# A change to a kernel

A Trainium2 kernel in raw Bass. Each change is traced through the code before it is run; then its result is given, and at the end why.

## The inputs

From the reference program:

~~~python
kernel_name = 'mk_prb_d1_jaxref_r4_5be171'
~~~

The reference program's inputs, by name, type and shape:

~~~text
L0_attn_x: float32 [8, 512, 256]
L0_attn_WQ: float32 [256, 256]
L0_attn_WK: float32 [256, 256]
L0_attn_WV: float32 [256, 256]
L0_attn_WO: float32 [256, 256]
L0_ffn_Wq: float32 [16, 256, 64]
L0_ffn_Wk: float32 [16, 256, 64]
L0_ffn_Wv: float32 [16, 8, 256, 64]
L0_ffn_Wo: float32 [16, 8, 64, 256]
L0_ffn_Wsel_v: float32 [16, 8, 256]
L0_ffn_Wsel_o: float32 [16, 8, 256]
L0_ffn_ln1_g: float32 [256]
L0_ffn_ln1_b: float32 [256]
L0_ffn_ln2_g: float32 [256]
L0_ffn_ln2_b: float32 [256]
L0_ffn_W1: float32 [256, 1024]
L0_ffn_b1: float32 [1024]
L0_ffn_W2: float32 [1024, 256]
L0_ffn_b2: float32 [256]
~~~

## The kernel

This version passes the check below. Parts that the changes do not touch are left out, as marked.

~~~python
from contextlib import ExitStack
import concourse.bass as bass
from concourse import mybir
B, S, D = 8, 512, 256
H = 16
CA = D // H
P, E = 64, 8
F = 1024
NROT = 32
HALF = NROT // 2
EPS = 1e-5
NP = 128
TT = S // NP
KC = D // NP
FC = F // NP
HP = H // 2
# ... lines 17 to 19 left out
STK = 6 * CA
STRIP = 2 * CA
BIG = 1e30
SIG_ONE = 17.4
PAIRS = B * HP
SLOTS = 8
UNITS = 2 * SLOTS
PRO, FIRST, INNER, LAST, TAIL = range(5)
BEHIND = ("R", "AT", "AC", "ON", "U", "UH", "UL", "J", "YA")
AHEAD = ("P", "V", "QK", "ST", "QH", "QL", "SO", "RP", "RS", "PA", "PB", "VN", "SQ", "SK")
PE_FILL = [[("R", 0), ("AT", 0), ("AC", 0)],
# ... lines 31 to 33 left out
           [("J", 3), ("V", 4), ("J", 4)],
           [("V", 5), ("J", 5), ("QK", 0), ("QK", 1)],
           [("J", 6), ("V", 6)],
           [("ST", 0), ("ST", 1), ("V", 7), ("J", 7)]]
# ... lines 38 to 45 left out
DVE_FILL = [[("ON", 0), ("U", 0), ("U", 1)],
            [("U", 2)],
            [("V", 0), ("U", 3), ("V", 1)],
            [("V", 2), ("U", 4), ("V", 3)],
            [("U", 5), ("V", 4), ("U", 6)],
            [("V", 5), ("U", 7), ("QL", 0), ("QL", 1)],
            [("V", 6), ("RECIP", 0)],
            [("V", 7), ("YA", 0)]]
# ... lines 54 to 62 left out
def present(kind, job):
    if job[0] in BEHIND:
        return kind in (INNER, LAST, TAIL)
    if job[0] in AHEAD:
        return kind in (PRO, FIRST, INNER)
    return kind in (FIRST, INNER, LAST)
# ... lines 69 to 75 stand in the diff
W_BASE[LAST] = W_BASE[INNER]
W_BASE[TAIL] = W_BASE[LAST] + len(W_JOBS[LAST])
def w_at(kind, it, job):
    i = W_BASE[kind] + W_JOBS[kind].index(job)
    return i % 2, it * (NW // 2) + i // 2, it * NW + i
def t_jobs(kind, bank):
    out = []
    for s in range(SLOTS):
        for j in fill(kind, PE_FILL, s):
            if (j[0] == "R" and bank == 0) or j == ("ST", bank):
                out.append(j)
        if kind in (FIRST, INNER, LAST):
# ... lines 88 to 92 left out
for i in range(2):
    T_BASE[PRO, i] = 0
    T_BASE[FIRST, i] = len(T_JOBS[PRO, i])
    T_BASE[INNER, i] = T_BASE[LAST, i] = T_BASE[FIRST, i] + len(T_JOBS[FIRST, i]) - NT[i]
    T_BASE[TAIL, i] = T_BASE[LAST, i] + len(T_JOBS[LAST, i])
def t_at(kind, it, bank, job):
    return it * NT[bank] + T_BASE[kind, bank] + T_JOBS[kind, bank].index(job)
def build(nc, x, wqk, wv, wo, wsel, w_out, w1, w2, b1, rows, ident, ident_h, mask, rope, rank, out):
    f32, bf16, f32r = mybir.dt.float32, mybir.dt.bfloat16, mybir.dt.float32r
    ALU, ACT, AX = mybir.AluOpType, mybir.ActivationFunctionType, mybir.AxisListType
# ... lines 103 to 105 left out
    gv_d = nc.dram_tensor("gv_d", (HP, B, NP, TT * 2 * E), f32).ap()
    go_d = nc.dram_tensor("go_d", (B, HP, 2, E, S), f32).ap()
    a_d = nc.dram_tensor("a_d", (B, HP, 2, CA, S), f32).ap()
    den_d = nc.dram_tensor("den_d", (B, HP, 2, S), f32).ap()
    rden_d = nc.dram_tensor("rden_d", (B, H, S), f32).ap()
    with ExitStack() as ctx:
        def sb(name, shape, dt=f32):
            return ctx.enter_context(nc.sbuf_tensor(name, shape, dt))
        def sem(name):
            return ctx.enter_context(nc.semaphore(name))
        ident_sb = sb("ident_sb", [NP, NP])
# ... lines 117 to 134 left out
        go = sb("go", [NP, E, S])
# ... lines 136 to 166 left out
        best = sb("best", [NP, TT, 2 * H])
        rest = rot[:, 0].rearrange("q t g c -> q g t c")
        pe8 = pt_e[:].rearrange("q j t s -> q (j t) s")
        pc8 = pt_c[:].rearrange("q j t s -> q (j t) s")
        def rows_view(ap):
            return ap.rearrange("q a (c n) -> q (a c) n", n=D)
# ... lines 173 to 179 stand in the diff
        goT_out = pe8[:, 6]
        wsel_sb = vm[:, 0].rearrange("q (k n) -> q k n", k=KC)
        w1_sb = go[:, 0:4].rearrange("q (k a) s -> q k (a s)", k=KC)
        w2_sb = go[:, 4:8].rearrange("q a (c n) -> q (a c) n", n=D)
        hT = pe8
        x_c = x_sb
        s1 = [rows_view(probs[:, 0]), rows_view(pc8[:, 4:6])]
        s1T = probs[:, 1]
        acc = rows_view(pc8[:, 6:8])
# ... lines 189 to 194 left out
        bank = [ctx.enter_context(nc.psum_tensor(f"bank{i}", [NP, S], f32)) for i in range(8)]
        ybank = bank[0:2]
        sbank = bank[2:4]
        tbank = bank[4:6]
        wbank = bank[6:8]
# ... lines 200 to 205 left out
        wq_split = sem("wq_split")
        wv_split = [sem("wv_split0"), sem("wv_split1")]
        wo_split = [sem("wo_split0"), sem("wo_split1")]
        norm_step = sem("norm_step")
# ... lines 210 to 217 stand in the diff
        gates_ready = sem("gates_ready")
        xs_out = sem("xs_out")
        gv_stored = sem("gv_stored")
        go_stored = sem("go_stored")
# ... lines 222 to 256 left out
        resid_ready = sem("resid_ready")
        fin_step = sem("fin_step")
        fin_ready = sem("fin_ready")
# ... lines 260 to 265 stand in the diff
            return 2 * b + 2 if b < B - 1 else 2 * b + 1
        block = ctx.enter_context(nc.Block())
        @block.sync
        def _(sp):
            for dst, src in ((ident_sb[:], ident), (ident_hb[:], ident_h), (mask_sb[:], mask), (rope_sb[:], rope),
                             (rank_sb[:], rank), (b1_sb[:], b1), (wsel_sb, wsel)):
                sp.dma_start(dst, src).then_inc(consts_in, 16)
# ... lines 273 to 282 left out
            load_wq(0)
            for j in range(2):
                load_wv(0, j)
# ... lines 286 to 297 stand in the diff
                if b > 0:
                    store_gates(b - 1)
                if b == 1:
# ... lines 301 to 310 stand in the diff
                sp.dma_start(gv[:].rearrange("q t j e -> q (t j e)"), gv_d[bass.ds(p, 1), bass.ds(b, 1)].rearrange("o r q c -> (o r q) c")).then_inc(gv_in, 16)
            def load_go(p, b, half):
                es = slice(half * E // 2, (half + 1) * E // 2)
                for j in range(2):
                    sp.dma_start(go[j * P:(j + 1) * P, es, :], go_d[bass.ds(b, 1), bass.ds(p, 1), j, es, :].rearrange("o r e s -> (o r) e s").to_broadcast([P, E // 2, S])).then_inc(go_in[half], 16)
# ... lines 316 to 321 left out
            def v_full(kind, it, i):
                sp.wait_ge(w_full, w_at(kind, it, ("V", i))[2] + 1)
            def v_gated(kind, it):
                at, prior, _ = w_at(kind, it, ("V", 7))
                sp.wait_ge(w_free[at], prior + 1)
            def body(p, b, kind, before=None, after=None, weights=False, more=False):
# ... lines 328 to 334 left out
                if before is not None:
                    store_a(*before, kind, it)
                    sp.wait_ge(u_ready, it * E - E // 2)
# ... lines 338 to 342 left out
                if after is not None:
                    v_full(kind, it, 3)
                    load_x(after[1], 0)
                if before is not None:
                    sp.wait_ge(u_ready, it * E)
                load_go(p, b, 1)
                if after is not None:
                    v_full(kind, it, 7)
                    load_x(after[1], 1)
                    v_gated(kind, it)
# ... lines 353 to 359 stand in the diff
            v_gated(PRO, 0)
            load_gv(0, 1)
            def middle(p):
# ... lines 363 to 370 left out
            with sp.Fori(1, HP - 1) as p:
# ... lines 372 to 374 left out
            body(HP - 1, 0, INNER, before=(HP - 2, B - 1), after=(HP - 1, 2))
            middle(HP - 1)
            body(HP - 1, B - 2, INNER, before=(HP - 1, B - 3))
            body(HP - 1, B - 1, LAST, before=(HP - 1, B - 2))
# ... lines 379 to 383 left out
            store_a(HP - 1, B - 1, TAIL, PAIRS - 1)
# ... lines 385 to 387 left out
            sp.wait_ge(wo_split[1], HP)
            sp.dma_start(den_all, den_d.rearrange("b p j s -> (b p j) s")).then_inc(den_in, 16)
            sp.wait_ge(u_ready, E * PAIRS)
            sp.dma_start(w1_sb, w1).then_inc(c_in, 16)
            sp.dma_start(w2_sb, w2).then_inc(c_in, 16)
            def load_aT(b):
                for k in range(KC):
                    sp.dma_start(aT[:, k], a_d[b, k * HP // 2:(k + 1) * HP // 2].rearrange("p j c s -> (p j c) s")).then_inc(aT_in, 16)
                    sp.dma_start(rden_b[:, k], rden_d[b, k * HP:(k + 1) * HP].unsqueeze(1).to_broadcast([HP, CA, S])).then_inc(aT_in, 16)
# ... lines 397 to 399 left out
            sp.wait_ge(o_done, E * PAIRS)
# ... lines 401 to 412 left out
        def _(pool):
# ... lines 414 to 418 left out
            def halves(high, low, src, zeros, step, done):
                nc.gpsimd.tensor_tensor(high, src, zeros, ALU.add).then_inc(wsplit_step, 1)
# ... lines 421 to 430 left out
            def split_wo(p, j):
                pool.wait_ge(st_in[j], 32 * p + 32)
                es = slice(j * E // 2, (j + 1) * E // 2)
                halves(wo_h[:, es].rearrange("q (a e) d -> q a (e d)", a=2), wo_l[:, es].rearrange("q (a e) d -> q a (e d)", a=2),
                       st[:, j].rearrange("q (a n) -> q a n", a=2),
                       zero_hb[:, None, :].to_broadcast([NP, 2, S]), 5 * p + 4 + j, wo_split[j])
            def split_x(b):
# ... lines 438 to 447 stand in the diff
                n = it + 1 if kind != PRO else 0
                def step(k):
                    pool.wait_ge(pool_step, n * 5 + k)
# ... lines 451 to 462 left out
                def do(job):
                    name, e = job
                    if name == "VC":
# ... lines 466 to 468 left out
                        nc.gpsimd.tensor_tensor(v_sb[:].rearrange("q t j c -> q (t j c)"), v_next[:].rearrange("q t j c -> q (t j c)"), zero_hb[:], ALU.add).then_inc(vc_ready, 1)
                    elif name == "VA":
# ... lines 471 to 473 left out
                        nc.gpsimd.tensor_tensor(va[:, :, :, 0:CA], va_next[:], zero_hb[:, 0:TT * 2 * CA].rearrange("q (t j c) -> q t j c", t=TT, j=2), ALU.add).then_inc(vc_ready, 1)
                    elif name == "UL":
                        of = it - 1 if kind != TAIL else it
                        pool.wait_ge(uh_done, of * E + e + 1)
                        nc.gpsimd.tensor_tensor(u_l[:, e % 2], uf[:, e % 2], u_h.bitcast(f32)[:, e % 2], ALU.subtract).then_inc(ul_done, 1)
                    elif name == "RD":
# ... lines 480 to 482 left out
                        nc.gpsimd.tensor_tensor(rden_w[:].rearrange("q t j c -> q (t j) c"), rden[:].rearrange("q t j -> q (t j)").unsqueeze(2).to_broadcast([NP, TT * 2, P]),
                                                zero_hb[:].rearrange("q (t c) -> q t c", c=P), ALU.add).then_inc(rden_wide, 1)
                    elif name == "RP":
# ... lines 486 to 491 left out
                        nc.gpsimd.tensor_tensor(rot[:, 3], c, cos, ALU.mult).then_inc(pool_step, 1)
                    elif name == "RS":
                        step(1)
                        nc.gpsimd.tensor_tensor(a, rot[:, 0], rot[:, 1], ALU.subtract)
                        nc.gpsimd.tensor_tensor(c, rot[:, 2], rot[:, 3], ALU.add).then_inc(rope_ready, 1)
                    elif name == "PA":
                        nc.gpsimd.tensor_tensor(part[:, :, :, 0, :], src, zeros, ALU.add).then_inc(pool_step, 1)
                        step(2)
                        nc.gpsimd.tensor_tensor(rest, src, part[:, :, :, 0, :], ALU.subtract).then_inc(pool_step, 1)
                    elif name == "PB":
                        step(3)
                        nc.gpsimd.tensor_tensor(part[:, :, :, 1, :], rest, zeros, ALU.add).then_inc(pool_step, 1)
# ... lines 504 to 507 left out
                    elif name == "SQ":
                        step(5)
                        nc.gpsimd.tensor_tensor(sq[:, :, 0:3, :], pq[:, :, 0:1, :].to_broadcast([NP, 2 * TT, 3, CA]),
                                                zero_hb[:, 0:6 * TT * CA].rearrange("q (g s c) -> q g s c", s=3, c=CA), ALU.add)
# ... lines 512 to 517 left out
                for s in range(SLOTS):
                    for job in fill(kind, POOL_FILL, s):
                        do(job)
                    if wv_next and s == SLOTS - 2:
                        split_wq(p + 1)
                    if wo_now and s == SLOTS - 2:
                        pool.wait_ge(o_done, (it - 1) * E + E // 2)
                        split_wo(p, 0)
                if wo_now:
                    pool.wait_ge(o_done, it * E)
                    split_wo(p, 1)
                if wv_next:
                    for j in range(2):
# ... lines 531 to 536 stand in the diff
            body(INNER, B - 2, 0, wv_next=True)
            body(INNER, B - 1)
            with pool.Fori(1, HP - 1) as p:
                body(INNER, p * B, p, wo_now=True)
# ... lines 541 to 544 left out
            body(INNER, PAIRS - B, HP - 1, wo_now=True)
# ... lines 546 to 548 left out
            body(TAIL, PAIRS - 1)
            pool.wait_ge(c_in, 64)
            for b in range(B):
                pool.wait_ge(acc_ready, b + 1)
                nc.gpsimd.tensor_tensor(acc, acc, rows_sb[:, 2:3, :].to_broadcast([NP, TT, D]), ALU.mult).then_inc(fin_step, 1)
                pool.wait_ge(fin_step, 2 * b + 1)
                nc.gpsimd.tensor_tensor(acc, acc, rows_sb[:, 3:4, :].to_broadcast([NP, TT, D]), ALU.add).then_inc(fin_step, 1)
# ... lines 556 to 559 left out
                nc.gpsimd.tensor_tensor(fin, acc, x_c[b % 2], ALU.add).then_inc(fin_ready, 1)
        @block.tensor
        def _(pe):
            pe.wait_ge(consts_in, 7 * 16)
            pe.wait_ge(zeroed, 3)
            def turn_in(b):
# ... lines 566 to 578 stand in the diff
                    for t in (2 * i, 2 * i + 1):
                        for k in range(KC):
                            mm = nc.tensor.matmul(bank[2 + i][:, (t % 2) * D:(t % 2 + 1) * D], y_sb[:, b, k, t * NP:(t + 1) * NP], wsel_sb[:, k, :], start=k == 0, stop=k == KC - 1)
# ... lines 582 to 599 stand in the diff
                for lh, ll, rh, rl in chunks:
                    for lhs, rhs in ((lh, rh), (lh, rl), (ll, rh)):
                        n += 1
                        last = nc.tensor.matmul(out, lhs, rhs, start=n == 1, stop=n == 3 * len(chunks))
                return last
            def scores(s, n, first=False):
# ... lines 606 to 609 left out
                if s % 2 == 0:
                    for i, (q, k) in enumerate(((q_h, k_h), (q_h, k_l), (q_l, k_h))):
                        for j in range(2):
                            rows_j = slice(j * P, (j + 1) * P)
                            mm = nc.tensor.matmul(sbank[j][:], q[rows_j, qs], k[rows_j, :], start=i == 0, stop=i == 2)
                            if i == 2:
                                mm.then_inc(s_full, 1)
# ... lines 617 to 620 left out
            def body(kind, it):
                n = it + 1 if kind != PRO else 0
                of = it if kind == TAIL else it - 1
                def w_bank(job):
                    at, prior, _ = w_at(kind, it, job)
                    if kind != PRO or W_JOBS[PRO].index(job) > 1:
                        pe.wait_ge(w_free[at], prior)
                    return wbank[at]
                def t_bank(i, job):
                    if kind != PRO:
                        pe.wait_ge(t_free[i], t_at(kind, it, i, job))
                    return tbank[i]
                def turn(s):
                    for j in range(2):
                        o = t_bank(j, ("turn", s))
                        pe.wait_ge(exp_done, it * UNITS + 2 * s + j + 1)
                        for c in range(TT if s % 2 == 0 else s // 2 + 1):
                            mm = nc.tensor.transpose(o[:, c * NP:(c + 1) * NP], probs[:, s % 2, j, c * NP:(c + 1) * NP], ident_sb[:])
                        mm.then_inc(t_full[j], 1)
# ... lines 640 to 654 left out
                def turn_heads(i):
                    o = w_bank(("QK", i))
                    pe.wait_ge(rope_ready, n + 1)
                    for t in range(TT):
                        mm = nc.tensor.transpose(o[:, t * NP:(t + 1) * NP], raw[:, t, i * NP:(i + 1) * NP], ident_sb[:])
                    mm.then_inc(w_full, 1)
                def turn_stack(i):
                    o = t_bank(i, ("ST", i))
                    pe.wait_ge(stack_ready, n + 1)
                    for g in range(2):
                        for t in range(TT):
                            mm = nc.tensor.transpose(o.bitcast(bf16)[0:STK, (g * TT + t) * NP:(g * TT + t + 1) * NP],
                                                     stack[:, 2 * i + g, t].rearrange("q s c -> q (s c)"), ident_hb[:])
                    mm.then_inc(t_full[i], 1)
                def turn_rden():
                    o = t_bank(0, ("R", 0))
                    pe.wait_ge(rden_wide, of + 1)
                    for t in range(TT):
                        mm = nc.tensor.transpose(o[:, t * NP:(t + 1) * NP], rden_w[:, t].rearrange("q j c -> q (j c)"), ident_sb[:])
                    mm.then_inc(t_full[0], 1)
# ... lines 675 to 680 left out
                def attend():
# ... lines 682 to 684 left out
                    for k in range(TT):
                        for j in range(2):
                            mm = nc.tensor.matmul(o[j * P:(j + 1) * P, :], v_sb[:, k, j, :], pt_e[:, j, k, :], start=k == 0, stop=k == TT - 1)
                    mm.then_inc(w_full, 1)
                def attend_causal():
# ... lines 690 to 692 left out
                    for k in range(TT):
                        for j in range(2):
                            mm = nc.tensor.matmul(o[j * STRIP:(j + 1) * STRIP, k * NP:S], va[:, k, j, :], pt_c[:, j, k, k * NP:S], start=k == 0, stop=k == TT - 1,
                                                  skip_group_check=True)
                    mm.then_inc(w_full, 1)
                def mix(e):
                    pe.wait_ge(uh_done, of * E + e + 1)
                    pe.wait_ge(ul_done, of * E + e + 1)
# ... lines 701 to 704 left out
                    for i in range(KC):
                        c = slice(i * NP, (i + 1) * NP)
                        for k, (w, u) in enumerate(((wo_h, u_h), (wo_h, u_l), (wo_l, u_h))):
                            mm = nc.tensor.matmul(ybank[i][:], w[:, e, c], u[:, e % 2], start=e == 0 and k == 0, stop=e == E - 1 and k == 2,
                                                  skip_group_check=True)
                    mm.then_inc(o_done, 1)
                def do(job):
                    name, i = job
                    if name == "P":
                        project(i)
                    elif name == "V":
                        values(i)
                    elif name == "QK":
                        turn_heads(i)
                    elif name == "ST":
                        turn_stack(i)
                    elif name == "R":
                        turn_rden()
                    elif name == "AT":
                        attend()
                    elif name == "AC":
                        attend_causal()
                    else:
                        mix(i)
                def heads_ready():
                    for i in range(2):
                        at, prior, _ = w_at(kind, it, ("QK", i))
                        pe.wait_ge(w_free[at], prior + 1)
                    pe.wait_ge(qk_high, 2 * n + 2)
                def stack_turned():
                    for i in range(2):
                        if kind == FIRST:
                            pe.wait_ge(t_free[i], t_at(PRO, 0, i, ("ST", i)) + 1)
                        elif kind == INNER or kind == LAST:
                            pe.wait_ge(t_free[i], t_at(INNER, it, i, ("ST", i)) + 1 - NT[i])
                if kind in (PRO, TAIL):
# ... lines 741 to 746 stand in the diff
                for s in range(SLOTS):
                    if s == 0:
                        stack_turned()
                    if s < SLOTS - 1:
                        scores(s + 1, it)
                    elif kind != LAST:
                        heads_ready()
                        scores(0, n)
                    for job in fill(kind, PE_FILL, s):
# ... lines 756 to 761 stand in the diff
            body(LAST, PAIRS - 1)
            body(TAIL, PAIRS - 1)
            pe.wait_ge(y_free, PAIRS + 1)
            pe.wait_ge(exp_done, PAIRS * UNITS)
            for i in range(2):
                at, prior, _ = w_at(TAIL, PAIRS - 1, (("AT", "AC")[i], 0))
# ... lines 768 to 770 left out
            pe.wait_ge(t_free[0], t_at(TAIL, PAIRS - 1, 0, ("R", 0)) + 1)
# ... lines 772 to 775 left out
            def turn_y(b):
                for i in range(2):
                    o = c_bank(f"y{i}", b)
                    for t in (2 * i, 2 * i + 1):
                        for k in range(KC):
                            mm = nc.tensor.transpose(o[:, (t % 2) * D + k * NP:(t % 2) * D + (k + 1) * NP], y_sb[:, b, k, t * NP:(t + 1) * NP], ident_sb[:])
                    mm.then_inc(c_full[f"y{i}"], 1)
            def turn_s1(b):
                pe.wait_ge(s1_ready, b + 1)
                for k in range(KC):
                    o = c_bank(f"w{k}", s1T_at(b))
                    for t in range(TT):
                        mm = nc.tensor.transpose(o[:, t * NP:(t + 1) * NP], s1[b % 2][:, t, k * NP:(k + 1) * NP], ident_sb[:])
                    mm.then_inc(c_full[f"w{k}"], 1)
            def hidden(b, f):
# ... lines 791 to 794 left out
                for k in range(KC):
                    mm = nc.tensor.matmul(o[:], w1_sb[:, k, f * NP:(f + 1) * NP], s1T[:, k, :], start=k == 0, stop=k == KC - 1)
                mm.then_inc(c_full[f"f{f % 2}"], 1)
            def rows_of(name, at, lhs, w, chunks):
                for i in range(2):
                    o = c_bank(f"{name}{i}", at)
                    for t in (2 * i, 2 * i + 1):
                        for k in range(chunks):
                            mm = nc.tensor.matmul(o[:, (t % 2) * D:(t % 2 + 1) * D], lhs[:, k, t * NP:(t + 1) * NP], w[:, k, :], start=k == 0, stop=k == chunks - 1)
                    mm.then_inc(c_full[f"{name}{i}"], 1)
# ... lines 805 to 820 left out
        def _(act):
            act.wait_ge(consts_in, 7 * 16)
            nc.scalar.activation(primer[:, 0:1], ident_sb[0:1, 0:1], ACT.Copy).then_inc(a_stored, 16)
            def roots(n):
                act.wait_ge(var_ready, n + 1)
                nc.scalar.activation(root[:], var[:], ACT.Sqrt).then_inc(root_ready, 1)
            def turned_in(b):
# ... lines 828 to 861 stand in the diff
                    act.wait_ge(nmax_ready, n * UNITS + 2 * s + j + 1)
                    kw = {"accum_out": den[:, qt, j:j + 1]} if s % 2 == 0 else {}
                    nc.scalar.activation(probs[:, s % 2, j, 0:w], sbank[j][:, 0:w], ACT.Exp, bias=nmax[:, 2 * s + j:2 * s + j + 1], **kw).then_inc(exp_done, 1)
            def body(kind, it):
                n = it + 1 if kind != PRO else 0
                of = it if kind == TAIL else it - 1
                def turned(s):
                    qt = s // 2
                    m = TT if s % 2 == 0 else qt + 1
                    dst = pt_e if s % 2 == 0 else pt_c
                    for j in range(2):
                        act.wait_ge(t_full[j], t_at(kind, it, j, ("turn", s)) + 1)
                        nc.scalar.activation(dst[:, j, 0:m, qt * NP:(qt + 1) * NP], tbank[j][:, 0:m * NP].rearrange("q (c m) -> q c m", m=NP),
                                             ACT.Copy).then_inc(t_free[j], 1)
# ... lines 876 to 879 left out
                def do(job):
                    name, i = job
                    if name == "P":
                        o, free = w_filled(job)
                        if i == 0 and kind != PRO:
                            act.wait_ge(stack_ready, n)
                        nc.scalar.activation(raw[:, i, :], o[:, 0:NPROJ], ACT.Copy).then_inc(free, 1)
                    elif name == "QH":
                        o, _ = w_filled(("QK", i))
                        nc.scalar.activation((q_h, k_h)[i][:], o[:], ACT.Copy, scale=(P ** -0.5, 1.0)[i]).then_inc(qk_high, 1)
                    elif name == "SO":
                        act.wait_ge(t_full[i], t_at(kind, it, i, ("ST", i)) + 1)
                        nc.scalar.activation(stackT[:, 2 * i:2 * i + 2, :], tbank[i].bitcast(bf16)[0:STK, :].rearrange("q (g s) -> q g s", g=2),
                                             ACT.Copy, scale=(CA ** -0.5, 1.0)[i]).then_inc(t_free[i], 1)
                    elif name == "AT":
                        o, free = w_filled(job)
                        nc.scalar.activation(oo[:, 0], o[:], ACT.Copy).then_inc(free, 1)
                    elif name == "AC":
                        o, free = w_filled(job)
                        act.wait_ge(a_stored, 64 * of + 16)
                        nc.scalar.activation(a_out[:], o[0:2 * STRIP, :], ACT.Copy).then_inc(free, 1)
                    else:
                        act.wait_ge(u_ready, of * E + i + 1)
                        act.wait_ge(o_done, of * E + i - 1) if kind == TAIL or i > 1 else None
                        nc.scalar.activation(u_h[:, i % 2], uf[:, i % 2], ACT.Copy).then_inc(uh_done, 1)
                if kind in (PRO, TAIL):
# ... lines 906 to 911 stand in the diff
                    if s < SLOTS - 1:
                        exps(s + 1, it)
                    elif kind != LAST:
                        exps(0, n)
                    for job in fill(kind, ACT_FILL, s):
# ... lines 917 to 922 stand in the diff
            body(LAST, PAIRS - 1)
            body(TAIL, PAIRS - 1)
            def s1_out(b):
                for k in range(KC):
                    act.wait_ge(c_full[f"w{k}"], s1T_at(b) + 1)
                    nc.scalar.activation(s1T[:, k, :], cbank[f"w{k}"][:], ACT.Copy).then_inc(c_free[f"w{k}"], 1)
# ... lines 929 to 942 left out
        def _(dve):
# ... lines 944 to 947 left out
            def made(ins):
                nonlocal nb
                nb += 1
                ins.then_inc(norm_step, 1)
                dve.wait_ge(norm_step, nb)
            def normalize(dst, src, n):
                for t in range(TT):
                    last = nc.vector.bn_stats(stats[:, t, :], src(t))
                made(last)
                for t in range(TT):
                    last = nc.vector.bn_aggr(mv[:, t, :], stats[:, t, :])
                made(last)
                nc.vector.tensor_scalar(var[:], mv[:, :, 1], EPS, None, ALU.add).then_inc(var_ready, 1)
                dve.wait_ge(root_ready, n + 1)
                made(nc.vector.reciprocal(rstd[:], root[:]))
                made(nc.vector.tensor_tensor(root[:], var[:], rstd[:], ALU.mult))
                made(nc.vector.tensor_tensor(root[:], root[:], rstd[:], ALU.mult))
                made(nc.vector.tensor_scalar(root[:], root[:], -0.5, 1.5, ALU.mult, ALU.add))
                made(nc.vector.tensor_tensor(rstd[:], rstd[:], root[:], ALU.mult))
                for t in range(TT):
                    last = nc.vector.tensor_scalar(dst[:, t, :], src(t), mv[:, t, 0:1], rstd[:, t:t + 1], ALU.subtract, ALU.mult)
                return last
# ... lines 970 to 1008 stand in the diff
                for j in range(2):
                    dve.wait_ge(s_full, n * UNITS + 2 * s + j + 1)
                    nc.vector.tensor_reduce(nmax[:, 2 * s + j:2 * s + j + 1], sbank[j][:, 0:w], AX.X, ALU.max, negate=True).then_inc(nmax_ready, 1)
            def body(kind, it):
                n = it + 1 if kind != PRO else 0
                of = it if kind == TAIL else it - 1
# ... lines 1015 to 1018 left out
                def v_gate(i):
                    j, t = V_ORDER[i]
                    o, free, count = w_filled(("V", i))
                    if i == 0:
                        dve.wait_ge(gv_in, 16 * n + 16)
                        if kind != PRO:
                            dve.wait_ge(vc_ready, 2 * n)
                    g = gv[:, t, j:j + 1, :].to_broadcast([NP, P, E])
                    m = vm[:, i % 2].rearrange("q (c e) -> q c e", e=E)
                    nc.vector.tensor_tensor(m, o[:].rearrange("q (c e) -> q c e", e=E), g, ALU.mult).then_inc(free, 1)
                    dve.wait_ge(free, count)
                    nc.vector.tensor_reduce(v_next[:, t, j, :], m, AX.X, ALU.add).then_inc(v_ready, 1)
                def do(job):
                    name, i = job
                    if name == "V":
                        v_gate(i)
                    elif name == "QL":
                        o, free, _ = w_filled(("QK", i))
                        dve.wait_ge(qk_high, 2 * n + i + 1)
                        if i == 0:
                            last = nc.vector.scalar_tensor_tensor(q_l[:], o[:], P ** -0.5, q_h.bitcast(f32)[:], ALU.mult, ALU.subtract)
                        else:
                            last = nc.vector.tensor_tensor(k_l[:], o[:], k_h.bitcast(f32)[:], ALU.subtract)
                        last.then_inc(free, 1)
                    elif name == "RECIP":
                        dve.wait_ge(exp_done, it * UNITS + 14)
                        if kind != FIRST:
                            dve.wait_ge(rden_wide, it)
                        nc.vector.reciprocal(rden[:].rearrange("q t j -> q (t j)"), den[:].rearrange("q t j -> q (t j)")).then_inc(rden_ready, 1)
                    elif name == "ON":
                        _, free, count = w_filled(("AT", 0))
                        dve.wait_ge(free, count)
                        r = t_at(kind, it, 0, ("R", 0)) + 1
                        dve.wait_ge(t_full[0], r)
                        nc.vector.tensor_tensor(oo[:, 1], oo[:, 0], tbank[0][:], ALU.mult).then_inc(t_free[0], 1)
                        dve.wait_ge(t_free[0], r)
                    elif name == "U":
                        if i % 4 == 0:
                            dve.wait_ge(go_in[i // 4], 32 * of + 32)
                        if i > 1 or kind == TAIL:
                            dve.wait_ge(ul_done, of * E + i - 1)
                        nc.vector.tensor_tensor(uf[:, i % 2], oo[:, 1], go[:, i], ALU.mult).then_inc(u_ready, 1)
                    else:
                        dve.wait_ge(o_done, of * E + E)
                        b = (it + 7) & 7 if kind == INNER else of % B
                        for k in range(KC):
# ... lines 1065 to 1075 stand in the diff
                        row_max(s + 1, it)
                    elif kind != LAST:
                        row_max(0, n)
                    for job in fill(kind, DVE_FILL, s):
                        do(job)
            body(PRO, 0)
# ... lines 1082 to 1085 left out
            body(TAIL, PAIRS - 1)
            def row(i):
                return rows_sb[:, i:i + 1, :].to_broadcast([NP, TT, D])
            def first_norm(b, n):
# ... lines 1090 to 1093 left out
                last = normalize(s1[b % 2], lambda t: cbank[f"y{t // 2}"][:, (t % 2) * D:(t % 2 + 1) * D], n)
                made(last)
                for i in range(2):
                    nc.vector.memset(primer[:, 3 + i:4 + i], 0.0).then_inc(c_free[f"y{i}"], 1)
                made(nc.vector.tensor_tensor(s1[b % 2], s1[b % 2], row(0), ALU.mult))
                nc.vector.tensor_tensor(s1[b % 2], s1[b % 2], row(1), ALU.add).then_inc(s1_ready, 1)
            def with_bias(b):
# ... lines 1101 to 1103 left out
                made(nc.vector.tensor_tensor(s1[b % 2], s1[b % 2], row(4), ALU.add))
# ... lines 1105 to 1108 left out
            for b in range(B):
# ... lines 1110 to 1113 left out
                nc.vector.tensor_tensor(aT[:], aT[:], rden_b[:], ALU.mult).then_inc(aT_ready, 1)
# ... lines 1115 to 1122 left out
                for i in range(2):
                    dve.wait_ge(c_full[f"w{i}"], wo_at(b) + 1)
                    last = nc.vector.tensor_tensor(x_c[b % 2][:, 2 * i:2 * i + 2, :], cbank[f"w{i}"][:].rearrange("q (t d) -> q t d", t=2), x_c[b % 2][:, 2 * i:2 * i + 2, :], ALU.add)
                    last.then_inc(c_free[f"w{i}"], 1)
# ... lines 1127 to 1168 left out
~~~

## The check

Each version is built for the chip and then run in the instruction-level simulator with its race detector on. The run must end, and the outputs must be finite and agree with the reference within bounds. A version can fail by a data race, a semaphore race, a deadlock, NaN or inf, wrong values, a read of memory that it has not written, or a refusal by the build. The simulator fills memory that was never written with NaN and refuses most reads of bytes that still belong to an earlier tile. The race detector takes semaphore waits and drains, with what follows from them, as order. Queue order serves between TensorE's matmuls and transposes, except in the row-tile case below; on another engine it does not order a compute instruction's write after an earlier compute instruction's read, whatever the distance. It also counts as data races, when nothing orders them, two engines on one PSUM bank and 32-partition quadrant, reads included; two matmuls from different row tiles of one tiling mode into one bank and quadrant; and two Pool instructions in which different Q7 cores both read or both write the same 16 partitions, the cores being counted from each operand's start partition. A wait on an engine's compute instruction covers its earlier compute instructions. Most reads of SBUF or PSUM bytes last written under another tensor's name are refused, padding included.

## Change 1, to the kernel above

~~~diff
--- before.py
+++ after.py
@@ -69,7 +69,8 @@
 def fill(kind, table, s):
     return [j for j in table[s] if present(kind, j)]
 def fills(kind, table):
-    return [j for s in range(SLOTS) for j in fill(kind, table, s)]
+    jobs = [j for s in range(SLOTS) for j in fill(kind, table, s)]
+    return sorted(jobs, key=lambda j: j[0] in ("QK", "ST")) if kind == PRO else jobs
 W_JOBS = {k: [j for j in fills(k, PE_FILL) if j[0] in ("AT", "AC", "P", "V", "QK")] for k in range(5)}
 NW = len(W_JOBS[INNER])
 W_BASE = {PRO: 0, FIRST: len(W_JOBS[PRO]), INNER: len(W_JOBS[PRO]) + len(W_JOBS[FIRST]) - NW}
@@ -173,7 +174,7 @@
         x_sb = [rows_view(pc8[:, 2 * i:2 * i + 2]) for i in range(2)]
         xn = [rows_view(pc8[:, 4 + 2 * i:6 + 2 * i]) for i in range(2)]
         logit = [rows_view(go[:, 2 * i:2 * i + 2]) for i in range(2)]
-        sig, level = rows_view(go[:, 4:6]), rows_view(go[:, 6:8])
+        sig = [rows_view(go[:, 4 + 2 * i:6 + 2 * i]) for i in range(2)]
         pick, two = rows_view(pe8[:, 0:2]), rows_view(pe8[:, 2:4])
         gv_out = pe8[:, 4].rearrange("q (p t n) -> q p t n", p=HP, t=TT)
         go_out = pe8[:, 5].rearrange("q (t n) -> q t n", t=TT)
@@ -210,8 +211,11 @@
         xn_ready = sem("xn_ready")
         var_ready = sem("var_ready")
         root_ready = sem("root_ready")
-        a_full = [sem(f"a_full{i}") for i in range(5)]
-        a_free = [sem(f"a_free{i}") for i in range(5)]
+        a_full = [sem(f"a_full{i}") for i in range(4)]
+        a_free = [sem(f"a_free{i}") for i in range(4)]
+        clip_ready = sem("clip_ready")
+        chosen = sem("chosen")
+        gate_step = sem("gate_step")
         xh_ready = sem("xh_ready")
         xl_ready = sem("xl_ready")
         sig_ready = sem("sig_ready")
@@ -260,6 +264,10 @@
         out_stored = sem("out_stored")
         cbank = {"w0": bank[6], "w1": bank[7], "y0": bank[2], "y1": bank[3],
                  "f0": bank[4], "f1": bank[5], "z0": bank[0], "z1": bank[1]}
+        def turn_at(k, b):
+            return max(0, 2 * b - 1) if k == 1 else b
+        def gates_at(b):
+            return 2 * b + 2 if b < B - 1 else 2 * b + 1
         def s1T_at(b):
             return max(0, 2 * b - 1)
         def wo_at(b):
@@ -286,12 +294,11 @@
             def store_gates(b):
                 sp.wait_ge(gates_ready, b + 1)
                 sp.dma_start(gv_d[:, b].rearrange("p q c -> q p c"), gv_out.rearrange("q p t n -> q p (t n)")).then_inc(gv_stored, 16)
-                sp.wait_ge(a_free[4], b + 1)
+                sp.wait_ge(a_free[1], gates_at(b) + 1)
                 sp.dma_start(go_d[b].rearrange("p j e s -> (p j e) s"), goT_out).then_inc(go_stored, 16)
             for b in range(B):
                 if b + 2 < B:
                     sp.wait_ge(xn_ready, b + 1)
-                    sp.wait_ge(a_full[1], b + 1)
                     load_x_rows(b + 2)
                 sp.wait_ge(xl_ready, b + 1)
                 sp.dma_start(xs_d[b].rearrange("h q c -> q h c"), xx.bitcast(f32)[:].rearrange("q h l k c -> q h (l k c)")).then_inc(xs_out, 16)
@@ -301,10 +308,7 @@
                     for j in range(2):
                         sp.wait_ge(wv_split[j], 1)
                         load_wo(0, j)
-            store_gates(B - 1)
             sp.wait_ge(xs_out, 16 * B)
-            sp.wait_ge(gv_stored, 16 * B)
-            sp.wait_ge(go_stored, 16 * B)
             def load_x(b, half):
                 sp.dma_start(xx.bitcast(f32)[:, half].rearrange("q l k c -> q (l k c)"), xs_d[bass.ds(b, 1), half].rearrange("o q c -> (o q) c")).then_inc(x_in[half], 16)
             def load_gv(p, b):
@@ -353,7 +357,11 @@
                     load_gv(*after)
             for half in range(2):
                 load_x(0, half)
+            sp.wait_ge(gv_stored, 16)
             load_gv(0, 0)
+            store_gates(B - 1)
+            sp.wait_ge(gv_stored, 16 * B)
+            sp.wait_ge(go_stored, 16 * B)
             for half in range(2):
                 v_full(PRO, 0, 4 * half + 3)
                 load_x(1, half)
@@ -438,10 +446,26 @@
                 pool.wait_ge(xh_ready, b + 1)
                 nc.gpsimd.tensor_tensor(xx[:, :, 1].rearrange("q h k c -> q k h c"), y_sb[:, b].rearrange("q k (h c) -> q k h c", h=2),
                                         xx.bitcast(f32)[:, :, 0].rearrange("q h k c -> q k h c"), ALU.subtract).then_inc(xl_ready, 1)
+            def clip(b):
+                pool.wait_ge(sig_ready, b + 1)
+                nc.gpsimd.tensor_scalar(logit[b % 2], logit[b % 2], SIG_ONE, None, ALU.min).then_inc(clip_ready, 1)
+            def gates(b):
+                pool.wait_ge(chosen, b + 1)
+                nc.gpsimd.tensor_tensor(pick, pick, two, ALU.add).then_inc(gate_step, 1)
+                if b > 0:
+                    pool.wait_ge(gv_stored, 16 * b)
+                    pool.wait_ge(a_full[1], gates_at(b - 1) + 1)
+                pool.wait_ge(gate_step, b + 1)
+                nc.gpsimd.tensor_tensor(gv_out.rearrange("q p t n -> q t p n"), sig[b % 2][:, :, 0:H * E].rearrange("q t (p n) -> q t p n", p=HP),
+                                        pick[:, :, 0:H * E].rearrange("q t (p n) -> q t p n", p=HP), ALU.mult)
+                nc.gpsimd.tensor_tensor(go_out, sig[b % 2][:, :, H * E:], pick[:, :, H * E:], ALU.mult).then_inc(gates_ready, 1)
             early = {0: lambda: split_wq(0), 1: lambda: split_wv(0, 0), 2: lambda: split_wv(0, 1),
                      3: lambda: split_wo(0, 0), 4: lambda: split_wo(0, 1)}
             for b in range(B):
                 split_x(b)
+                clip(b)
+                if b > 0:
+                    gates(b - 1)
                 if b in early:
                     early[b]()
             def body(kind, it, p=None, wv_next=False, wo_now=False):
@@ -531,6 +555,7 @@
                         pool.wait_ge(w_full, w_at(kind, it, ("V", 5 + 2 * j))[2] + 1)
                         split_wv(p + 1, j)
             body(PRO, 0)
+            gates(B - 1)
             body(FIRST, 0)
             with pool.Fori(1, B - 2) as b:
                 body(INNER, b)
@@ -566,13 +591,13 @@
                 pe.wait_ge(xn_ready, b + 1)
                 for k in range(KC):
                     if b > 0:
-                        pe.wait_ge(a_free[k], b)
+                        pe.wait_ge(a_free[k], turn_at(k, b))
                     for t in range(TT):
                         mm = nc.tensor.transpose(bank[k][:, t * NP:(t + 1) * NP], xn[b % 2][:, t, k * NP:(k + 1) * NP], ident_sb[:])
                     mm.then_inc(a_full[k], 1)
             def gate_logits(b):
                 for k in range(KC):
-                    pe.wait_ge(a_free[k], b + 1)
+                    pe.wait_ge(a_free[k], turn_at(k, b) + 1)
                 for i in range(2):
                     if b > 0:
                         pe.wait_ge(a_free[2 + i], b)
@@ -582,18 +607,16 @@
                     mm.then_inc(a_full[2 + i], 1)
             def turn_gates(b):
                 pe.wait_ge(gates_ready, b + 1)
-                if b > 0:
-                    pe.wait_ge(a_free[4], b)
+                pe.wait_ge(a_free[1], gates_at(b))
                 for t in range(TT):
-                    mm = nc.tensor.transpose(bank[4][:, t * NP:(t + 1) * NP], go_out[:, t, :], ident_sb[:])
-                mm.then_inc(a_full[4], 1)
+                    mm = nc.tensor.transpose(bank[1][:, t * NP:(t + 1) * NP], go_out[:, t, :], ident_sb[:])
+                mm.then_inc(a_full[1], 1)
             for b in range(B):
                 turn_in(b)
                 gate_logits(b)
                 if b > 0:
                     turn_gates(b - 1)
-            turn_gates(B - 1)
-            for free in a_free:
+            for free in a_free[2:4]:
                 pe.wait_ge(free, B)
             def three(out, chunks):
                 n = 0
@@ -741,6 +764,7 @@
                     for job in fills(kind, PE_FILL):
                         do(job)
                     if kind == PRO:
+                        turn_gates(B - 1)
                         heads_ready()
                         scores(0, 0, first=True)
                     return
@@ -756,6 +780,8 @@
                         do(job)
                     turn(s)
             body(PRO, 0)
+            pe.wait_ge(a_free[0], B)
+            pe.wait_ge(a_free[1], 2 * B)
             body(FIRST, 0)
             with pe.Fori(1, PAIRS - 1) as it:
                 body(INNER, it)
@@ -828,34 +854,33 @@
                 if b > 0:
                     act.wait_ge(xs_out, 16 * b)
                 for k in range(KC):
-                    act.wait_ge(a_full[k], b + 1)
+                    act.wait_ge(a_full[k], turn_at(k, b) + 1)
                     nc.scalar.activation(y_sb[:, b, k, :], bank[k][:], ACT.Copy)
                     last = nc.scalar.activation(xx[:, :, 0, k, :], bank[k][:].rearrange("q (h c) -> q h c", h=2), ACT.Copy)
                     last.then_inc(a_free[k], 1)
-                act.wait_ge(a_free[1], b + 1)
+                act.wait_ge(a_free[1], turn_at(1, b) + 1)
                 nc.scalar.activation(primer[:, 1:2], ident_sb[0:1, 0:1], ACT.Copy).then_inc(xh_ready, 1)
             def logits_out(b):
+                if b > 1:
+                    act.wait_ge(gates_ready, b - 1)
                 for i in range(2):
                     act.wait_ge(a_full[2 + i], b + 1)
                     nc.scalar.activation(logit[b % 2][:, 2 * i:2 * i + 2, :], bank[2 + i][:].rearrange("q (t n) -> q t n", t=2), ACT.Copy).then_inc(a_free[2 + i], 1)
                 act.wait_ge(a_free[3], b + 1)
-                if b > 0:
-                    act.wait_ge(gates_ready, b)
-                nc.scalar.activation(sig, logit[b % 2], ACT.Sigmoid).then_inc(sig_ready, 1)
+                nc.scalar.activation(sig[b % 2], logit[b % 2], ACT.Sigmoid).then_inc(sig_ready, 1)
             def gates_out(b):
-                act.wait_ge(a_full[4], b + 1)
+                act.wait_ge(a_full[1], gates_at(b) + 1)
                 if b > 0:
                     act.wait_ge(go_stored, 16 * b)
-                nc.scalar.activation(goT_out, bank[4][:], ACT.Copy).then_inc(a_free[4], 1)
+                nc.scalar.activation(goT_out, bank[1][:], ACT.Copy).then_inc(a_free[1], 1)
             roots(0)
             for b in range(B):
+                turned_in(b)
+                logits_out(b)
                 if b + 1 < B:
                     roots(b + 1)
-                turned_in(b)
-                logits_out(b)
                 if b > 0:
                     gates_out(b - 1)
-            gates_out(B - 1)
             def exps(s, n):
                 qt, w = s // 2, S if s % 2 == 0 else (s // 2 + 1) * NP
                 for j in range(2):
@@ -906,6 +931,7 @@
                     for job in fills(kind, ACT_FILL):
                         do(job)
                     if kind == PRO:
+                        gates_out(B - 1)
                         exps(0, 0)
                     return
                 for s in range(SLOTS):
@@ -917,6 +943,7 @@
                         do(job)
                     turned(s)
             body(PRO, 0)
+            act.wait_ge(go_stored, 16 * B)
             body(FIRST, 0)
             with act.Fori(1, PAIRS - 1) as it:
                 body(INNER, it)
@@ -970,39 +997,33 @@
             def norm_in(b):
                 dve.wait_ge(xa_in[b % 2], 16 * (b // 2) + 16)
                 if b > 1:
-                    dve.wait_ge(a_full[1], b - 1)
+                    dve.wait_ge(a_full[1], turn_at(1, b - 2) + 1)
                 normalize(xn[b % 2], lambda t: x_sb[b % 2][:, t, :], b).then_inc(xn_ready, 1)
             def choose(b):
-                for i in range(2):
-                    dve.wait_ge(a_free[2 + i], b + 1)
-                scores8 = level.rearrange("q t (g e) -> q (t g) e", e=E)
+                level = logit[b % 2]
+                groups = level.rearrange("q t (g e) -> q (t g) e", e=E)
                 one = pick.rearrange("q t (g e) -> q (t g) e", e=E)
                 other = two.rearrange("q t (g e) -> q (t g) e", e=E)
                 top = best[:].rearrange("q t g -> q (t g)")
                 wide = [NP, TT * 2 * H, E]
                 top_b = top.unsqueeze(2).to_broadcast(wide)
                 rank_b = rank_sb[:, None, :].to_broadcast(wide)
-                made(nc.vector.tensor_scalar(level, logit[b % 2], SIG_ONE, None, ALU.min))
+                dve.wait_ge(clip_ready, b + 1)
                 for dst in (one, other):
-                    made(nc.vector.tensor_reduce(top, scores8, AX.X, ALU.max))
-                    made(nc.vector.tensor_tensor(dst, scores8, top_b, ALU.is_equal))
+                    made(nc.vector.tensor_reduce(top, groups, AX.X, ALU.max))
+                    if b > 0 and dst is one:
+                        dve.wait_ge(gates_ready, b)
+                    made(nc.vector.tensor_tensor(dst, groups, top_b, ALU.is_equal))
                     made(nc.vector.tensor_tensor(dst, dst, rank_b, ALU.mult))
                     made(nc.vector.tensor_reduce(top, dst, AX.X, ALU.max))
-                    made(nc.vector.tensor_tensor(dst, dst, top_b, ALU.is_equal))
+                    last = nc.vector.tensor_tensor(dst, dst, top_b, ALU.is_equal)
                     if dst is one:
+                        made(last)
                         made(nc.vector.scalar_tensor_tensor(level, pick, -BIG, level, ALU.mult, ALU.add))
-                made(nc.vector.tensor_tensor(pick, pick, two, ALU.add))
-                dve.wait_ge(sig_ready, b + 1)
-                if b > 0:
-                    dve.wait_ge(gv_stored, 16 * b)
-                    dve.wait_ge(a_full[4], b)
-                nc.vector.tensor_tensor(gv_out.rearrange("q p t n -> q t p n"), sig[:, :, 0:H * E].rearrange("q t (p n) -> q t p n", p=HP),
-                                        pick[:, :, 0:H * E].rearrange("q t (p n) -> q t p n", p=HP), ALU.mult)
-                nc.vector.tensor_tensor(go_out, sig[:, :, H * E:], pick[:, :, H * E:], ALU.mult).then_inc(gates_ready, 1)
+                last.then_inc(chosen, 1)
             norm_in(0)
-            for b in range(B):
-                if b + 1 < B:
-                    norm_in(b + 1)
+            for b in range(B - 1):
+                norm_in(b + 1)
                 choose(b)
             def row_max(s, n):
                 w = S if s % 2 == 0 else (s // 2 + 1) * NP
@@ -1065,11 +1086,17 @@
                             y = y_sb[:, bass.ds(b, 1), k, :].rearrange("q o s -> q (o s)")
                             last = nc.vector.tensor_tensor(y, ybank[k][:], y, ALU.add)
                         last.then_inc(y_free, 1)
-                if kind in (PRO, TAIL):
+                if kind == TAIL:
                     for job in fills(kind, DVE_FILL):
                         do(job)
-                    if kind == PRO:
-                        row_max(0, 0)
+                    return
+                if kind == PRO:
+                    for i in range(8):
+                        do(("V", i))
+                    choose(B - 1)
+                    for i in range(2):
+                        do(("QL", i))
+                    row_max(0, 0)
                     return
                 for s in range(SLOTS):
                     if s < SLOTS - 1:
~~~

### Trace

1. Hunks, in order.
- `fills`: PRO list sorted, QK and ST last; touches `W_JOBS[PRO]`.
- `sig` becomes two buffers over `go[:, 4:8]`; `level` goes.
- Semaphores: `a_full`/`a_free` shrink to 4; `clip_ready`, `chosen`, `gate_step` are new; `turn_at`, `gates_at` index bank 1.
- SP: `store_gates` waits on `a_free[1]`; the `a_full[1]` wait before `load_x_rows` goes; the last `store_gates` moves after `load_gv(0, 0)`.
- Pool: `clip`, `gates`, and `gates(B - 1)` after PRO.
- PE: gate transposes move from bank 4 to bank 1; the last one is inside PRO; new `a_free` waits follow PRO.
- ACT: reordered loop, double `sig`, last `gates_out` in PRO, `go_stored` wait before FIRST.
- DVE: `choose` loses clip and products; the last `choose` sits between V and QL.

2. Do the bank 1 counts agree? `(it + 7) & 7` gives B = 8. PE order is T0, T1, G0, T2, G1, ..., T7, G6, then G7. `turn_at(1, b)` gives 0, 1, 3, ..., 13; `gates_at` gives 2, 4, ..., 14, and 15 for b=7. T2 waits `a_free[1]` ≥ 3, after G0 is copied out; G7 waits ≥ 15. ACT copies T0, T1, G0, T2 in the same order. The total is 16, which meets `pe.wait_ge(a_free[1], 2 * B)`. Counts close.

3. Does the loop start? b=0: DVE `norm_in(0)`, `norm_in(1)`; ACT `roots(0)`, `turned_in(0)`, `logits_out(0)`, `roots(1)`; Pool `clip(0)`; DVE `choose(0)`. b=1: Pool `gates(0)` needs `chosen` 1; ACT `roots(2)` needs `norm_in(2)`, whose rows were loaded by SP at b=0; then `gates_out(0)` and `store_gates(0)`. b=2: Pool `gates(1)` waits `gv_stored` 16 and `a_full[1]` ≥ 3, both from b=1. SP at b=1 waits `wv_split[1]`, done by Pool after `gates(1)`; `store_gates(0)` stands before that wait, so no cycle. A middle trip b=4: `logits_out(4)` waits `gates_ready` 3, Pool's trip 3. Closed.

4. Shared gate buffers. `logits_out(b)` overwrites `logit[b % 2]` and `sig[b % 2]` after `gates_ready` ≥ b-1, hence after `gates(b-2)` and, through `chosen`, after `choose(b-2)`. `clip(b)` writes after `sig_ready`. `pick` is rewritten after `gates_ready` b, the increment on Pool's last product. `best` is rewritten after an earlier read; `made` in `norm_in(b+2)`, or the V `free` waits before the last `choose`, cover it. `gate_step` orders the in-place sum before the products. The Pool operands are SBUF and start at partition 0, and min, add and mult are elementwise. Closed.

5. Is x overwritten early without the `a_full[1]` wait? `load_x_rows` writes `x_sb`, read only by `normalize`, whose last instruction carries `xn_ready`. `xn` is separate, guarded by `turn_at(1, b - 2) + 1`. Closed.

6. PRO order. QK0 moves from two places before the end of V to after V7; two V jobs move up by two, so bank parity `i % 2` is kept. DVE frees V0 to V7, then QL0 and QL1, matching PE's order. ACT names are P, QH, SO, so its sort changes nothing. `T_JOBS` uses `fill` and has one ST per bank. Closed.

7. Does the PRO tail end? DVE's V0 needs `gv_in` 16, from `load_gv(0, 0)` after `gv_stored` ≥ 16. That value is long past: `gates(6)` needed `gv_stored` ≥ 96. `choose(7)` needs `clip_ready` 8 and `gates_ready` 7, both before PRO on Pool. Then QL frees QK; Pool finishes its printed PRO jobs and runs `gates(7)`; PE transposes; ACT copies; SP stores. SP's wait holds back only the batch 1 loads and later loads, which nothing printed in PRO reads. `vm[:, 0]`, holding `wsel_sb`, is overwritten by V0 after `w_full`, behind the last `gate_logits` on PE. Bank 1 is not touched by P, V, QK, ST or scores. No deadlock appears.

8. What must be over before FIRST writes `pt_e`? Views on it: `pick, two` at 0:4, `gv_out` at 4, `go_out` at 5, `goT_out` at 6. ACT's `turned(0)` writes `dst[:, j, 0:m, qt * NP:(qt + 1) * NP]` with m=4, so for j=1 it writes columns 0 to 127 of `pe8[:, 4]` to `pe8[:, 7]`. `pick`, `two` and `go_out` are read before `gates_out(7)` by Pool and PE. `goT_out` is read by the go DMA, closed by `act.wait_ge(go_stored, 16 * B)`. `gv_out` is read by `sp.dma_start(gv_d[:, b]...)`, signalled only by `gv_stored`.

9. Does something else order that gv DMA before ACT's write? The only wait on `gv_stored` ≥ 128 is SP's, after the last `store_gates`. It gates `load_x(1, ...)`, `load_gv(0, 1)` and later loads. In FIRST slot 0, PE runs `scores(1, 0)`, then fill 0, `("R", 0), ("AT", 0), ("AC", 0)`, all absent in FIRST, then `turn(0)`, whose waits are `t_free` and `exp_done`. DVE slot 0 is ON, U, U, absent too; `row_max(1, 0)` waits `s_full`. ACT waits `nmax_ready`, then `t_full`. No batch 1 load is needed yet: DVE's V0, with `gv_in` 32, is in slot 2. The lead-in lines of `scores` are left out, so a hidden wait there is not visible.

10. Can `go_stored` stand for `gv_stored`? Both DMAs are issued by SP, gv first. The Trainium skill's DMA page says completion is not FIFO per issuing engine and that the ordering available is the completion semaphore of the DMA itself. It also says an increment lands after earlier writes of that SDMA engine; both transfers span 128 partitions and likely use all 16 engines, so silicon may hide this. A detector that takes semaphore waits as order sees no edge from the gv read to ACT's write. Before the change SP waited for both stores before `load_x(0, ...)`, so all of PRO followed them.

11. Remaining places. `go` is overwritten by FIRST's `load_go` after SP's `gates_ready` 8 and both store waits. `load_gv(0, 1)` follows `gv_stored` 128. `xx` is reloaded after `xs_out` 128. These close.

12. Weighing: counts, banks and the PRO chain hold. One access is left open: the last gv DMA's read of `pe8[:, 4]` against ACT's first `turned(0)` write in FIRST. The wait added there names only the go store. The forecast is a data race, tempered by the chance that the detector orders the two SP transfers.

Verdict before the run: it fails with a data race (chance of passing: 42 in 100).

### Result

The version passed the check. It also gave the right result on a Trainium2 chip.

## Why change 1 passed

A near version deadlocked:

~~~text
DeadlockException: Deadlock detected!
simulate(): machine quiescent with 48 timeline(s) still parked — deadlock:
  core 0 I-130: parked on SemWait { wait: SyncWait { sync_type: semaphore, id: 131, ant_name: Some("gates_ready"), wait_mode: sem_ge_imm, wait_value: Some(8), wait_reg: None }, receive_overhead_ns: 0 }
  core 0 I-2289: parked on SemWait { wait: SyncWait { sync_type: semaphore, id: 141, ant_name: Some("w_free0"), wait_mode: sem_ge_imm, wait_value: Some(6), wait_reg: None }, receive_overhead_ns: 29 }
~~~

From that version to this one:

~~~diff
--- before.py
+++ after.py
@@ -70,5 +70,6 @@
     return [j for j in table[s] if present(kind, j)]
 def fills(kind, table):
-    return [j for s in range(SLOTS) for j in fill(kind, table, s)]
+    jobs = [j for s in range(SLOTS) for j in fill(kind, table, s)]
+    return sorted(jobs, key=lambda j: j[0] in ("QK", "ST")) if kind == PRO else jobs
 W_JOBS = {k: [j for j in fills(k, PE_FILL) if j[0] in ("AT", "AC", "P", "V", "QK")] for k in range(5)}
 NW = len(W_JOBS[INNER])
@@ -1091,12 +1092,9 @@
                     return
                 if kind == PRO:
-                    jobs = fills(kind, DVE_FILL)
-                    for job in jobs:
-                        if job[0] == "V":
-                            do(job)
+                    for i in range(8):
+                        do(("V", i))
                     choose(B - 1)
-                    for job in jobs:
-                        if job[0] != "V":
-                            do(job)
+                    for i in range(2):
+                        do(("QL", i))
                     row_max(0, 0)
                     return
~~~

The easiest place to break is the end of PRO, where DVE runs `choose(B - 1)` after all eight V jobs and only then QL. The rule comes from the code: `w_bank` lets PE write a bank only once the job two places earlier in `W_JOBS` has freed it. The table puts `("QK", 0), ("QK", 1)` after V5 and before V6. The near version kept that order.

The printed waits fit four P jobs (likely, as `raw[:, t, ...]` takes `range(TT)`). That puts QK0 at index 10 and V6 at index 12, both on bank 0, so V6 needs `w_free[0]` at 6. The sixth increment is QL0's. DVE held QL0 back until V6, V7 and `choose(7)` were done, while V6 could not be filled. The message shows that wait, `w_free0` at 6. It also shows `gates_ready` at 8, since `gates(7)` needs `choose(7)`.

`sorted(jobs, key=lambda j: j[0] in ("QK", "ST")) if kind == PRO` puts V6 at 10, V7 at 11 and QK at 12 and 13. Each V then waits only for P or V frees, and QK0's sixth free is V6's. Both the PE loop and `W_JOBS` go through `fills`, so order and counts move together. The respelled DVE loop gives the same order as before.

The trace in hindsight. The forecast was wrong. Step 10 went wrong: it said the detector "sees no edge from the gv read to ACT's write". SP issues the gv store before the go store on one queue, and both transfers span 128 partitions, so `act.wait_ge(go_stored, 16 * B)` likely covers both in the checker; the result names no pair.

For the chip, step 10 left at "likely" what the shapes settle. Each store has 128 as its slowest dimension, `(p j e)` being 8 × 2 × 8 for go, so by the DMA page each uses all 16 engines. There each engine's increment lands only after that engine's earlier writes, and a written gv byte has been read. The page's warning about completion order concerns a later DMA on fewer engines.

Step 6 reached the matching order of V and QL but did not test the unsorted order, so it never showed what the sort prevents.

To carry over. When a consumer defers some jobs of a list that rotates over two banks, check that the producer's order places no earlier-needed job behind a deferred free. Before calling a later DMA's semaphore insufficient for an earlier DMA's read on the same queue, count the engines each uses.
